# A change to a kernel

A Trainium2 kernel in Tile for eight cores. Each change is traced through the code before it is run; then its result is given, and at the end why.

## The inputs

From the reference program:

~~~python
kernel_name = 'mk_macaron_d1_jaxref_r4_7e7b45'
_drawn_inputs = setup_float32
def setup_float32(seed: int=0):
    np.random.seed(seed)
    _w = jnp.asarray
    def _L0_attn_setup():
        import jax, jax.numpy as jnp
        import numpy as np
        DT = 0.01
        DAMP_MIN = 0.0005
        BATCH, SEQ, D_IN, N_STATE = (16, 512, 256, 128)
        key = jax.random.key(0)
        k1, k2, k3, k4, k5 = jax.random.split(key, 5)
        u = jax.random.normal(k1, (BATCH, SEQ, D_IN), jnp.float32)
        A_real = jnp.minimum(jax.random.normal(k2, (N_STATE,), jnp.float32) * 0.1 - DAMP_MIN, -DAMP_MIN)
        A_imag = jax.random.normal(k3, (N_STATE,), jnp.float32)
        B = jax.random.normal(k4, (N_STATE, D_IN), jnp.float32) * 0.02
        C = jax.random.normal(k5, (D_IN, N_STATE), jnp.float32) * 0.02
        return {'u': u, 'A_real': A_real, 'A_imag': A_imag, 'B': B, 'C': C}
    _L0_attn_in = _L0_attn_setup()
    def _L0_ffn_setup():
        import jax, jax.numpy as jnp
        import numpy as np
        B, S, D, E, F = (2, 512, 256, 8, 1024)
        key = jax.random.key(0)
        ks = jax.random.split(key, 4)
        return {'hidden_states': jax.random.normal(ks[0], (B, S, D), dtype=jnp.float32), 'Wr': jax.random.normal(ks[1], (D, E), dtype=jnp.float32) * (1.0 / np.sqrt(D)), 'W1': jax.random.normal(ks[2], (E, D, F), dtype=jnp.float32) * (1.0 / np.sqrt(D)), 'b1': jnp.zeros((E, F), dtype=jnp.float32), 'W2': jax.random.normal(ks[3], (E, F, D), dtype=jnp.float32) * (1.0 / np.sqrt(F)), 'b2': jnp.zeros((E, D), dtype=jnp.float32)}
    _L0_ffn_in = _L0_ffn_setup()
    _d = {'L0_attn_u': _L0_attn_in['u'], 'L0_attn_A_real': _L0_attn_in['A_real'], 'L0_attn_A_imag': _L0_attn_in['A_imag'], 'L0_attn_B': _L0_attn_in['B'], 'L0_attn_C': _L0_attn_in['C'], 'L0_ffn_Wr': _L0_ffn_in['Wr'], 'L0_ffn_W1': _L0_ffn_in['W1'], 'L0_ffn_b1': _L0_ffn_in['b1'], 'L0_ffn_W2': _L0_ffn_in['W2'], 'L0_ffn_b2': _L0_ffn_in['b2']}
    _x0 = _d['L0_attn_u']
    _d['L0_attn_u'] = jax.random.normal(jax.random.fold_in(jax.random.key(0), 1), (1, 4096, 256), dtype=_x0.dtype)
    del _x0
    return _d
def setup_float32(seed=0):
    import zlib
    import numpy as np
    out = dict(_drawn_inputs(seed))
    spreads = {'L0_ffn_b1': (0.0, 0.279), 'L0_ffn_b2': (0.0, 0.1)}
    factors = {}
    for name, (base, spread) in spreads.items():
        noise = np.random.default_rng([zlib.crc32(name.encode()), seed]).standard_normal(out[name].shape)
        drawn = base * np.exp(spread * noise) if base else spread * noise
        out[name] = jnp.asarray(drawn.astype(out[name].dtype))
    for name, factor in factors.items():
        out[name] = (out[name] * factor).astype(out[name].dtype)
    return out
def setup_inputs():
    return {k: jnp.asarray(v).astype(jnp.bfloat16) for k, v in setup_float32(0).items()}
~~~

## The kernel

This version passes the check below.

~~~python
import math
from concourse import mybir
import concourse.bass as bass
from concourse.libnrt import PhysicalAddress, get_dma_mask_from_physical, logical_to_physical_core_id
F32 = mybir.dt.float32
BF16 = mybir.dt.bfloat16
F16 = mybir.dt.float16
ALU = mybir.AluOpType
ACTF = mybir.ActivationFunctionType
AX = mybir.AxisListType
E = 8
CAP = 64
BIG = 1024.0
def input_shard_spec():
    return {"L0_attn_u": (None, ("core_a", "core_b", "hbm"), None)}
class K:
    def __init__(self, tc, ins, outs, const, work, psum):
        self.tc, self.nc, self.ins, self.outs = tc, tc.nc, ins, outs
        self.c, self.w, self.ps = const, work, psum
    def bank(self, name, shape=None, dtype=F32, tag="h"):
        shape = shape or [128, 512]
        return self.ps.tile(shape, dtype, name=name, tag=tag)
    def loads(self):
        nc, c, ins = self.nc, self.c, self.ins
        self.x = c.tile([128, 4, 256], BF16, name="x")
        nc.sync.dma_start(out=self.x[:], in_=ins["L0_attn_u"][0].rearrange("(p j) d -> p j d", j=4))
        self.wr = c.tile([128, 2, 8], BF16, name="wr")
        nc.scalar.dma_start(out=self.wr[:], in_=ins["L0_ffn_Wr"].rearrange("(k p) e -> p k e", p=128))
        self.bmat = c.tile([128, 256], BF16, name="bmat")
        self.cmat = c.tile([128, 2, 128], BF16, name="cmat")
        self.b1r = c.tile([64, 128], BF16, name="b1r")
        self.ari = c.tile([128, 2], BF16, name="ari")
        nc.scalar.dma_start(out=self.ari[:, 0:1], in_=ins["L0_attn_A_real"].rearrange("(n o) -> n o", o=1))
        nc.scalar.dma_start(out=self.ari[:, 1:2], in_=ins["L0_attn_A_imag"].rearrange("(n o) -> n o", o=1))
        nc.scalar.dma_start(out=self.b1r[:], in_=ins["L0_ffn_b1"].rearrange("e (k p) -> (e k) p", p=128))
        self.w1 = c.tile([128, 8, 2, 1024], BF16, name="w1")
        self.w2 = c.tile([128, 8, 8, 256], BF16, name="w2")
        self.b2 = c.tile([8, 256], BF16, name="b2")
        nc.scalar.dma_start(out=self.b2[:], in_=ins["L0_ffn_b2"][:, :])
        for e in range(E):
            nc.sync.dma_start(out=self.w1[:, e], in_=ins["L0_ffn_W1"][e].rearrange("(k p) f -> p k f", p=128))
            nc.sync.dma_start(out=self.w2[:, e], in_=ins["L0_ffn_W2"][e].rearrange("(k p) d -> p k d", p=128))
            if e == 3:
                nc.scalar.dma_start(out=self.bmat[:], in_=ins["L0_attn_B"][:, :])
                nc.scalar.dma_start(out=self.cmat[:], in_=ins["L0_attn_C"].rearrange("(k p) n -> p k n", p=128))
    def consts(self):
        nc, c = self.nc, self.c
        warm = c.tile([128, 1], F32, name="warm")
        nc.vector.memset(warm[:], 0.0)
        nc.scalar.activation(out=warm[:], in_=warm[:], func=ACTF.Gelu)
        self.ident = c.tile([128, 128], BF16, name="ident")
        nc.gpsimd.memset(self.ident[:], 1.0)
        nc.gpsimd.affine_select(out=self.ident[:], in_=self.ident[:], compare_op=ALU.is_equal, fill=0.0,
                                base=0, pattern=[[-1, 128]], channel_multiplier=1)
        self.ltri = c.tile([128, 128], BF16, name="ltri")
        nc.gpsimd.memset(self.ltri[:], 1.0)
        nc.gpsimd.affine_select(out=self.ltri[:], in_=self.ltri[:], compare_op=ALU.is_gt, fill=0.0,
                                base=0, pattern=[[1, 128]], channel_multiplier=-1)
        self.ones = c.tile([128, 128], BF16, name="ones")
        nc.vector.memset(self.ones[:], 1.0)
        self.ones16 = c.tile([128, 64], F16, name="ones16")
        nc.vector.memset(self.ones16[:], 1.0)
        self.ident16 = c.tile([128, 128], F16, name="ident16")
        nc.vector.tensor_copy(out=self.ident16[:], in_=self.ident[:])
        self.iota = c.tile([128, 512], F16, name="iota")
        nc.gpsimd.iota(self.iota[:], pattern=[[256, 8], [1, 64]], base=0, channel_multiplier=0,
                       allow_small_or_imprecise_dtypes=True)
        self.e256 = c.tile([1, 4, 8], BF16, name="e256")
        nc.gpsimd.iota(self.e256[:], pattern=[[0, 4], [256, 8]], base=0, channel_multiplier=0,
                       allow_small_or_imprecise_dtypes=True)
        self.rev = c.tile([128, 8], F32, name="rev")
        nc.gpsimd.iota(self.rev[:], pattern=[[-1, 8]], base=8, channel_multiplier=0,
                       allow_small_or_imprecise_dtypes=True)
        self.ptsc = c.tile([128, 8], F32, name="ptsc")
        for s in range(2):
            nc.gpsimd.iota(self.ptsc[64 * s:64 * s + 64, :], pattern=[[256, 8]], base=0, channel_multiplier=1,
                           allow_small_or_imprecise_dtypes=True)
        self.mhalf = c.tile([128, 4], F32, name="mhalf")
        nc.gpsimd.memset(self.mhalf[:], -0.5)
        sps = self.bank("sps", [128, 8], tag="m")
        for k in range(2):
            nc.tensor.matmul(sps[:], lhsT=self.ones[:], rhs=self.wr[:, k, :], start=(k == 0), stop=(k == 1))
        ssum = c.tile([128, 8], F32, name="ssum")
        nc.vector.tensor_scalar(out=ssum[:], in0=sps[:], scalar1=-1.0 / 256, scalar2=None, op0=ALU.mult)
        self.wrc = c.tile([128, 2, 10], F32, name="wrc")
        nc.vector.memset(self.wrc[:, :, 8], -1.0 / 256)
        nc.vector.memset(self.wrc[:, :, 9], -1.0 / 4096)
        nc.vector.tensor_tensor(out=self.wrc[:, :, 0:8], in0=self.wr[:], in1=ssum[:].unsqueeze(1).to_broadcast([128, 2, 8]), op=ALU.add)
        self.wrh = c.tile([128, 2, 2, 10], BF16, name="wrh")
        nc.vector.tensor_copy(out=self.wrh[:, 0], in_=self.wrc[:])
        nc.vector.tensor_tensor(out=self.wrh[:, 1], in0=self.wrc[:], in1=self.wrh[:, 0], op=ALU.subtract)
    def consts2(self):
        nc, c = self.nc, self.c
        bps = self.bank("bps", [128, 64], BF16, tag="m")
        nc.tensor.transpose(bps[:], self.b1r[:], self.ident[0:64, 0:64])
        self.b1 = c.tile([128, 8, 8], F32, name="b1")
        nc.vector.tensor_copy(out=self.b1[:].rearrange("p e k -> p (e k)"), in_=bps[:])
    def consts3(self):
        nc, c = self.nc, self.c
        self.bt = c.tile([128, 2, 128], BF16, name="bt")
        self.ct = c.tile([128, 266], BF16, name="ct")
        tp = self.bank("tpb", [128, 2, 2, 128], BF16, tag="m")
        for k in range(2):
            nc.tensor.transpose(tp[:, 0, k], self.bmat[:, k * 128:(k + 1) * 128], self.ident[:])
            nc.tensor.transpose(tp[:, 1, k], self.cmat[:, k, :], self.ident[:])
        nc.scalar.copy(out=self.bt[:], in_=tp[:, 0])
        nc.scalar.copy(out=self.ct[:, 0:256].rearrange("p (k d) -> p k d", k=2), in_=tp[:, 1])
    def consts4(self):
        nc = self.nc
        cw = self.bank("cw", [128, 10], tag="m")
        for i in range(4):
            nc.tensor.matmul(cw[:], lhsT=self.cmat[:, i % 2, :], rhs=self.wrh[:, i // 2, i % 2, :], start=(i == 0), stop=(i == 3))
        nc.scalar.copy(out=self.ct[:, 256:266], in_=cw[:])
    def tables(self):
        nc, c = self.nc, self.c
        g = nc.gpsimd
        TT = lambda o, a, b, op: g.tensor_tensor(out=o, in0=a, in1=b, op=op)
        t = lambda n, *w: c.tile([128, *(w or (1,))], F32, name=n)
        cneg1, chalf = t("cneg1"), t("chalf")
        g.memset(cneg1[:], -1.0)
        g.memset(chalf[:], 0.5)
        z = t("z", 2)
        g.tensor_scalar(out=z[:], in0=self.ari[:], scalar1=0.005, scalar2=0.0, op0=ALU.mult, op1=ALU.add)
        zr, zi = z[:, 0:1], z[:, 1:2]
        mp, sq, den, rden = t("mp", 2), t("sq", 2), t("den"), t("rden")
        g.tensor_scalar(out=mp[:, 0:1], in0=zr, scalar1=-1.0, scalar2=1.0, op0=ALU.mult, op1=ALU.add)
        g.tensor_scalar(out=mp[:, 1:2], in0=zr, scalar1=1.0, scalar2=1.0, op0=ALU.mult, op1=ALU.add)
        omz, opz = mp[:, 0:1], mp[:, 1:2]
        TT(sq[:, 0:1], omz, omz, ALU.mult)
        TT(sq[:, 1:2], zi, zi, ALU.mult)
        TT(den[:], sq[:, 0:1], sq[:, 1:2], ALU.add)
        TT(rden[:], den[:], cneg1[:], ALU.pow)
        a, be, tmp = t("a", 2), t("be", 2), t("tmp", 2)
        TT(tmp[:, 0:1], opz, omz, ALU.mult)
        TT(tmp[:, 0:1], tmp[:, 0:1], sq[:, 1:2], ALU.subtract)
        TT(tmp[:, 1:2], zi, zi, ALU.add)
        TT(a[:], tmp[:], rden[:].to_broadcast([128, 2]), ALU.mult)
        TT(be[:, 0:1], omz, rden[:], ALU.mult)
        TT(be[:, 1:2], zi, rden[:], ALU.mult)
        g.tensor_scalar(out=be[:], in0=be[:], scalar1=0.1, scalar2=0.0, op0=ALU.mult, op1=ALU.add)
        self.nbi = t("nbi")
        g.tensor_scalar(out=self.nbi[:], in0=be[:, 1:2], scalar1=-1.0, scalar2=0.0, op0=ALU.mult, op1=ALU.add)
        self.be = be
        a2, r2, self.r, rr = t("a2", 2), t("r2"), t("r"), t("rr")
        TT(a2[:], a[:], a[:], ALU.mult)
        TT(r2[:], a2[:, 0:1], a2[:, 1:2], ALU.add)
        g.tensor_scalar(out=r2[:], in0=r2[:], scalar1=1e-30, scalar2=0.0, op0=ALU.max, op1=ALU.add)
        TT(self.r[:], r2[:], chalf[:], ALU.pow)
        TT(rr[:], self.r[:], cneg1[:], ALU.pow)
        self.a, self.rr = a, rr
    def cmul(self, eng, out, x, p, L, s=""):
        t = lambda n, *w: self.c.tile([128, *w], F32, name=n + s, tag=n + s)
        s1, s2, pm = t("s1", 2, 256), t("s2", 2, 256), t("pm", 2, 1)
        eng.tensor_scalar(out=pm[:, 0], in0=p[:, 1], scalar1=-1.0, scalar2=0.0, op0=ALU.mult, op1=ALU.add)
        eng.tensor_copy(out=pm[:, 1], in_=p[:, 1])
        eng.tensor_tensor(out=s1[:, :, 0:L], in0=x, in1=p[:, 0:1].to_broadcast([128, 2, L]), op=ALU.mult)
        eng.tensor_tensor(out=s2[:, :, 0:L], in0=x[:, ::-1], in1=pm[:].to_broadcast([128, 2, L]), op=ALU.mult)
        eng.tensor_tensor(out=out, in0=s1[:, :, 0:L], in1=s2[:, :, 0:L], op=ALU.add)
    def tables_b(self):
        nc, c = self.nc, self.c
        g = nc.gpsimd
        TT = lambda o, a, b, op: g.tensor_tensor(out=o, in0=a, in1=b, op=op)
        t = lambda n, *w: c.tile([128, *(w or (1,))], F32, name=n)
        self.u, self.rt = t("u", 2, 513), t("rt", 513)
        u, rt = self.u, self.rt
        g.memset(u[:, 0, 0:1], 1.0)
        g.memset(u[:, 1, 0:1], 0.0)
        g.memset(rt[:, 0:1], 1.0)
        TT(u[:, :, 1], self.a[:], self.rr[:].to_broadcast([128, 2]), ALU.mult)
        g.tensor_copy(out=rt[:, 1:2], in_=self.r[:])
        L = 1
        while L < 512:
            lo, hi = slice(1, L + 1), slice(L + 1, 2 * L + 1)
            self.cmul(g, u[:, :, hi], u[:, :, lo], u[:, :, L:L + 1], L)
            TT(rt[:, hi], rt[:, lo], rt[:, L:L + 1].to_broadcast([128, L]), ALU.mult)
            L *= 2
        self.at = c.tile([128, 2, 513], BF16, name="at")
        TT(self.at[:], u[:], rt[:].unsqueeze(1).to_broadcast([128, 2, 513]), ALU.mult)
    def tables_d(self):
        nc, c = self.nc, self.c
        g = nc.gpsimd
        TT = lambda o, a, b, op: g.tensor_tensor(out=o, in0=a, in1=b, op=op)
        t = lambda n, *w: c.tile([128, *(w or (1,))], F32, name=n)
        u, rt, be = self.u, self.rt, self.be
        cmul = lambda *a: self.cmul(g, *a)
        cr, A0, A1, A2, A4 = t("cr", 2, 16), t("A0", 2, 1), t("A1", 2, 1), t("A2", 2, 1), t("A4", 2, 1)
        g.memset(cr[:], 0.0)
        g.tensor_copy(out=cr[:, :, 7], in_=be[:])
        TT(A0[:, :, 0], u[:, :, 256], rt[:, 256:257].to_broadcast([128, 2]), ALU.mult)
        cmul(A1[:], A0[:], A0[:], 1)
        cmul(cr[:, :, 6:7], cr[:, :, 7:8], A1[:], 1)
        cmul(A2[:], A1[:], A1[:], 1)
        cmul(cr[:, :, 4:6], cr[:, :, 6:8], A2[:], 2)
        cmul(A4[:], A2[:], A2[:], 1)
        cmul(cr[:, :, 0:4], cr[:, :, 4:8], A4[:], 4)
        sel, seln = t("sel", 2, 8), t("seln", 8)
        g.tensor_copy(out=sel[:], in_=cr[:, :, bass.ds(8 - self.pid, 8)])
        g.tensor_scalar(out=seln[:], in0=sel[:, 1], scalar1=-1.0, scalar2=0.0, op0=ALU.mult, op1=ALU.add)
        self.wa, self.wb = t("wa", 8, 2), t("wb", 8, 2)
        g.tensor_copy(out=self.wa[:, :, 0], in_=sel[:, 0])
        g.tensor_copy(out=self.wa[:, :, 1], in_=seln[:])
        g.tensor_copy(out=self.wb[:, :, 0], in_=seln[:])
        g.tensor_scalar(out=self.wb[:, :, 1], in0=sel[:, 0], scalar1=-1.0, scalar2=0.0, op0=ALU.mult, op1=ALU.add)
    def tables_late(self):
        nc, c = self.nc, self.c
        self.ub = c.tile([128, 2, 512], F32, name="ub")
        self.ubt = c.tile([128, 2, 512], F32, name="ubt")
        ui = self.u[:, 1, 0:512]
        nc.scalar.activation(out=self.ubt[:, 0], in_=ui, func=ACTF.Copy, scale=self.nbi[:])
        nc.scalar.activation(out=self.ubt[:, 1], in_=ui, func=ACTF.Copy, scale=self.be[:, 0:1])
    def tables_ub(self):
        for i in range(2):
            self.nc.vector.scalar_tensor_tensor(out=self.ub[:, i], in0=self.u[:, 0, 0:512], scalar=self.be[:, i:i + 1], in1=self.ubt[:, i],
                                                op0=ALU.mult, op1=ALU.add)
    def tables_rev(self):
        self.atv = self.c.tile([128, 2, 4, 128], BF16, name="atv")
        for i in range(2):
            self.nc.scalar.copy(out=self.atv[:, i], in_=self.at[:, i, 0:512][:, ::-1].rearrange("n (p j) -> n j p", j=4))
    def tables_kt(self):
        nc = self.nc
        self.kt = self.c.tile([128, 2, 4, 128], BF16, name="kt")
        tp = self.bank("tpk", [128, 2, 4, 128], BF16, tag="m")
        for i in range(2):
            for j in range(4):
                nc.tensor.transpose(tp[:, i, j], self.atv[:, i, j], self.ident[:])
        nc.scalar.copy(out=self.kt[:], in_=tp[:])
    def rstd_of(self, var, s, n):
        g = self.nc.gpsimd
        rstd = self.w.tile([128, n], F32, name=f"rstd{s}")
        ve = self.w.tile([128, n], F32, name=f"ve{s}")
        g.tensor_scalar(out=ve[:], in0=var, scalar1=1e-5, scalar2=0.0, op0=ALU.add, op1=ALU.add)
        g.tensor_tensor(out=rstd[:], in0=ve[:], in1=self.mhalf[:, 0:n], op=ALU.pow)
        return rstd
    def xj(self, j):
        return self.acc[j // 2][:, j % 2]
    def add_x(self):
        nc = self.nc
        self.acc = [self.bank(f"acc{h}", [128, 2, 256], tag=f"acc{h}") for h in range(2)]
        for j in range(4):
            nc.tensor.matmul(self.xj(j), lhsT=self.ident[:], rhs=self.x[:, j], start=(j % 2 == 0), stop=False, skip_group_check=True)
    def first_logits(self):
        nc = self.nc
        lps = self.bank("lps1", [128, 4, 10], tag="m")
        xt = self.transpose_tokens(self.x, "r1")
        for j in range(4):
            for i in range(4):
                nc.tensor.matmul(lps[:, j], lhsT=xt[:, i % 2, j], rhs=self.wrh[:, i // 2, i % 2, :], start=(i == 0), stop=(i == 3))
        return lps
    def transpose_tokens(self, x, s):
        nc = self.nc
        xt = self.w.tile([128, 2, 4, 128], BF16, name=f"xt{s}")
        for k in range(2):
            tp = self.bank(f"tx{s}{k}", [128, 4, 128], BF16)
            for j in range(4):
                nc.tensor.transpose(tp[:, j], x[:, j, k * 128:(k + 1) * 128], self.ident[:])
            if k:
                nc.scalar.copy(out=xt[:, k], in_=tp[:])
            else:
                nc.vector.tensor_copy(out=xt[:, k], in_=tp[:])
        return xt
    def ffn(self, lps, s, hook, mid):
        nc, w = self.nc, self.w
        V = nc.vector
        b3 = lambda ap: ap.unsqueeze(2).to_broadcast([128, 4, 8])
        be_ = lambda ap: ap.unsqueeze(1).to_broadcast([128, 4, 8])
        t8 = lambda n, dt=F32: w.tile([128, 4, 8], dt, name=f"{n}{s}")
        t4 = lambda n: w.tile([128, 4], F32, name=f"{n}{s}")
        lg = lps[:, :, 0:8]
        src = self.xj if s == 2 else (lambda j: self.x[:, j])
        nm = w.tile([128, 4, 2], F32, name=f"nm{s}")
        V.tensor_copy(out=nm[:], in_=lps[:, :, 8:10])
        mx = t4("mx")
        V.tensor_reduce(out=mx[:], in_=lg, axis=AX.X, op=ALU.max)
        d, oh = t8("d"), t8("oh", BF16)
        V.tensor_tensor(out=d[:], in0=lg, in1=b3(mx[:]), op=ALU.subtract)
        key, km = t8("key"), t4("km")
        V.scalar_tensor_tensor(out=key[:], in0=d[:], scalar=0.0, in1=be_(self.rev[:]), op0=ALU.is_ge, op1=ALU.mult)
        V.tensor_reduce(out=km[:], in_=key[:], axis=AX.X, op=ALU.max)
        V.tensor_tensor(out=oh[:], in0=key[:], in1=b3(km[:]), op=ALU.is_equal)
        var = w.tile([128, 4, 2], F32, name=f"var{s}")
        junk = w.tile([128, 256], BF16, name=f"junk{s}")
        for j in (2, 3):
            nc.scalar.activation(out=junk[:], in_=src(j), func=ACTF.Square, bias=nm[:, j, 1:2], scale=1.0 / 16, accum_out=var[:, j, 1:2])
        rstd = [None, self.rstd_of(var[:, 2:4, 1], f"f{s}1", 2)]
        st = w.tile([128, 2, 6], F32, name=f"stf{s}")
        for j in range(2):
            V.bn_stats(out=st[:, j], in_=src(j))
            V.bn_aggr(out=var[:, j], in_=st[:, j])
        rstd[0] = self.rstd_of(var[:, 0:2, 1], f"f{s}0", 2)
        mid()
        xc = w.tile([128, 4, 256], BF16, name=f"xc{s}")
        for j in (2, 3, 0, 1):
            nc.scalar.activation(out=xc[:, j], in_=src(j), func=ACTF.Identity, bias=nm[:, j, 0:1])
        pps = self.bank(f"pps{s}", [128, 4, 8], tag="y")
        ohv = oh[:].rearrange("p (s j) e -> p s j e", j=2)
        pv = pps[:].rearrange("p (s j) e -> p s j e", j=2)
        nc.tensor.matmul(pps[:], lhsT=self.ones[0:1, :], rhs=self.e256[:], start=True, stop=False, skip_group_check=True)
        nc.tensor.matmul(pps[:], lhsT=self.ltri[:], rhs=oh[:], start=False, stop=False, skip_group_check=True)
        nc.tensor.matmul(pv[:, :, 1, :], lhsT=self.ones[:], rhs=ohv[:, :, 0, :], start=False, stop=True, skip_group_check=True)
        pe, col = t8("pe"), t4("col")
        V.tensor_tensor(out=pe[:], in0=pps[:], in1=oh[:], op=ALU.mult)
        V.tensor_reduce(out=col[:], in_=pe[:], axis=AX.X, op=ALU.add)
        P = w.tile([128, 4, 512], F16, name=f"P{s}", tag="P")
        xg = w.tile([128, 2, 8, 2, 64], BF16, name=f"xg{s}", tag="xg")
        gps = {}
        for h in (1, 0):
            for j in (2 * h, 2 * h + 1):
                V.tensor_scalar(out=P[:, j], in0=self.iota[:], scalar1=col[:, j:j + 1], scalar2=rstd[h][:, j % 2:j % 2 + 1], op0=ALU.is_equal, op1=ALU.mult)
            for k in range(2):
                gps[h, k] = self.bank(f"gps{s}{h}{k}")
                for j in range(2):
                    nc.tensor.matmul(gps[h, k][:], lhsT=xc[:, 2 * h + j, k * 128:(k + 1) * 128], rhs=P[:, 2 * h + j, :],
                                     start=(j == 0), stop=(j == 1))
        th, num, dn, p05 = t8("th"), t8("num"), t8("dn"), t4("p05")
        for h in range(2):
            V.tensor_tensor(out=th[:, 2 * h:2 * h + 2], in0=d[:, 2 * h:2 * h + 2], in1=rstd[h][:].unsqueeze(2).to_broadcast([128, 2, 8]), op=ALU.mult)
        for h in (1, 0):
            V.tensor_copy(out=xg[:, 0, :, h, :], in_=gps[h, 0][:].rearrange("p (e r) -> p e r", r=64))
            nc.scalar.copy(out=xg[:, 1, :, h, :], in_=gps[h, 1][:].rearrange("p (e r) -> p e r", r=64))
        PT = w.tile([128, 8, 256], BF16, name=f"PT{s}", tag="PT")
        oht = w.tile([8, 4, 128], BF16, name=f"oht{s}")
        ctb = w.tile([128, 2, 256], F16, name=f"ctb{s}")
        nc.scalar.activation(out=th[:], in_=th[:], func=ACTF.Tanh, scale=0.5)
        ctp = self.bank(f"ctp{s}", [128, 2, 2, 128], tag="m")
        dgs = [[w.tile([128, 128], F16, name=f"dg{s}{i}{j}") for j in range(4)] for i in range(2)]
        ohp = t8("ohp", BF16)
        def weights1():
            V.tensor_scalar(out=num[:], in0=th[:], scalar1=1.0, scalar2=None, op0=ALU.add)
            V.tensor_scalar(out=dn[:], in0=th[:], scalar1=-1.0, scalar2=1.0, op0=ALU.mult, op1=ALU.add)
            V.reciprocal(out=dn[:], in_=dn[:])
            V.tensor_tensor(out=num[:], in0=num[:], in1=dn[:], op=ALU.mult)
            V.tensor_reduce(out=p05[:], in_=num[:], axis=AX.X, op=ALU.add)
            V.tensor_scalar(out=p05[:], in0=p05[:], scalar1=2.0, scalar2=None, op0=ALU.mult)
            V.reciprocal(out=p05[:], in_=p05[:])
            V.tensor_tensor(out=ohp[:], in0=oh[:], in1=b3(p05[:]), op=ALU.mult)
        def weights2():
            for i, v in enumerate((col, p05)):
                for j in range(4):
                    V.tensor_scalar(out=dgs[i][j][:], in0=self.ident16[:], scalar1=v[:, j:j + 1], scalar2=None, op0=ALU.mult)
        def weights3():
            for i in range(2):
                for j in range(4):
                    h = j // 2
                    nc.tensor.matmul(ctp[64 * h:64 * h + 64, i, j % 2], lhsT=self.ones16[:], rhs=dgs[i][j][:], start=True, stop=True)
            nc.scalar.copy(out=ctb[:].rearrange("p i t -> p (i t)"), in_=ctp[:].rearrange("p i j t -> p (i j t)"))
        def weights4():
            otp = self.bank(f"otp{s}", [8, 4, 128], BF16, tag="m")
            for j in range(4):
                nc.tensor.transpose(otp[:, j], ohp[:, j], self.ident[:])
            nc.scalar.copy(out=oht[:], in_=otp[:])
        ysb = w.tile([128, 8, 256], BF16, name=f"ysb{s}", tag="ysb")
        hts = {}
        def slots(e):
            V.scalar_tensor_tensor(out=PT[:, e], in0=ctb[:, 0], scalar=self.ptsc[:, e:e + 1], in1=ctb[:, 1], op0=ALU.is_equal, op1=ALU.mult)
        def up(e):
            hb = w.tile([128, 8, 128], BF16, name=f"hb{s}{e}", tag="hb")
            ht = w.tile([128, 8, 128], BF16, name=f"ht{s}{e}", tag="ht")
            hts[e] = ht
            for q in range(2):
                hp = self.bank(f"hp{s}{e}{q}", [128, 4, 128])
                for f in range(4):
                    for k in range(2):
                        ff = 4 * q + f
                        nc.tensor.matmul(hp[:, f], lhsT=self.w1[:, e, k, ff * 128:(ff + 1) * 128],
                                         rhs=xg[:, k, e].rearrange("p s r -> p (s r)"), start=(k == 0), stop=(k == 1))
                V.tensor_tensor(out=hb[:, 4 * q:4 * q + 4], in0=hp[:],
                                in1=self.b1[:, e, 4 * q:4 * q + 4].unsqueeze(2).to_broadcast([128, 4, 128]), op=ALU.add)
                nc.scalar.activation(out=ht[:, 4 * q:4 * q + 4], in_=hb[:, 4 * q:4 * q + 4], func=ACTF.Gelu)
        def down(e):
            ht = hts.pop(e)
            yp = self.bank(f"yp{s}{e}", [128, 256], tag="y")
            for f in range(8):
                nc.tensor.matmul(yp[:], lhsT=ht[:, f], rhs=self.w2[:, e, f], start=(f == 0), stop=(f == 7))
            nc.scalar.copy(out=ysb[:, e], in_=yp[:])
        def back(e, hs):
            for j in range(2):
                for h in hs:
                    nc.tensor.matmul(self.acc[h][:, j], lhsT=PT[64 * h:64 * h + 64, e, j * 128:(j + 1) * 128],
                                     rhs=ysb[64 * h:64 * h + 64, e], start=False, stop=(e == 7), skip_group_check=True)
        todo = {0: weights1, 1: weights2, 2: weights3, 3: weights4}
        for e in range(E):
            up(e)
            if e >= 1:
                down(e - 1)
            if e in todo:
                todo[e]()
            if e == 5:
                for j in range(4):
                    nc.tensor.matmul(self.xj(j), lhsT=oht[:, j], rhs=self.b2[:], start=False, stop=False, skip_group_check=True)
            if e >= 4:
                slots(2 * e - 8)
                slots(2 * e - 7)
            hook(e)
        for e in range(6):
            back(e, (0, 1))
        down(7)
        for h in range(2):
            back(6, (h,))
            back(7, (h,))
    def ssm(self):
        nc, w, tc = self.nc, self.w, self.tc
        V = nc.vector
        xn = w.tile([128, 4, 256], BF16, name="xns")
        st = w.tile([128, 4, 6], F32, name="sts")
        mv = [w.tile([128, 2, 2], F32, name=f"mv{h}") for h in range(2)]
        nmr = [w.tile([128, 2], F32, name=f"nmrs{h}") for h in range(2)]
        rstd = [None, None]
        def stats(j):
            V.bn_stats(out=st[:, j], in_=self.xj(j))
            V.bn_aggr(out=mv[j // 2][:, j % 2], in_=st[:, j])
        def shift(h):
            V.scalar_tensor_tensor(out=nmr[h][:], in0=mv[h][:, :, 0], scalar=-1.0, in1=rstd[h][:], op0=ALU.mult, op1=ALU.mult)
        x1 = w.tile([128, 4, 256], F32, name="x1")
        xhl = w.tile([128, 2, 4, 256], BF16, name="xhl")
        def copies(h):
            nc.scalar.copy(out=x1[:, 2 * h:2 * h + 2], in_=self.acc[h][:])
            nc.scalar.copy(out=xhl[:, 0, 2 * h:2 * h + 2], in_=self.acc[h][:])
        stats(0)
        stats(1)
        copies(1)
        rstd[0] = self.rstd_of(mv[0][:, :, 1], "s0", 2)
        stats(2)
        stats(3)
        copies(0)
        rstd[1] = self.rstd_of(mv[1][:, :, 1], "s1", 2)
        shift(0)
        for j in range(2):
            nc.scalar.activation(out=xn[:, j], in_=self.xj(j), func=ACTF.Identity, bias=nmr[0][:, j:j + 1], scale=rstd[0][:, j:j + 1])
        shift(1)
        for j in range(2):
            V.tensor_scalar(out=xn[:, 2 + j], in0=self.xj(2 + j), scalar1=rstd[1][:, j:j + 1], scalar2=nmr[1][:, j:j + 1], op0=ALU.mult, op1=ALU.add)
        self.tables_ub()
        for h in range(2):
            nc.gpsimd.tensor_tensor(out=xhl[:, 1, 2 * h:2 * h + 2], in0=x1[:, 2 * h:2 * h + 2], in1=xhl[:, 0, 2 * h:2 * h + 2], op=ALU.subtract)
        gp = self.bank("gp", [128, 2, 256], tag="y")
        tx = [self.bank(f"txs{k}", [128, 4, 128], BF16) for k in range(2)]
        for j in range(4):
            for i in range(2):
                nc.tensor.matmul(gp[:, i], lhsT=self.kt[:, i, j], rhs=xn[:, j], start=(j == 0 and i == 0), stop=(j == 3), skip_group_check=True)
            if j < 2:
                for k in range(2):
                    nc.tensor.transpose(tx[k][:, j], xn[:, j, k * 128:(k + 1) * 128], self.ident[:])
        for k in range(2):
            for j in range(2, 4):
                nc.tensor.transpose(tx[k][:, j], xn[:, j, k * 128:(k + 1) * 128], self.ident[:])
        es = w.tile([128, 2], F32, name="es")
        ej = w.tile([128, 256], F32, name="ej")
        for i in range(2):
            V.scalar_tensor_tensor(out=ej[:], in0=gp[:, i], scalar=1.0, in1=self.bmat[:], op0=ALU.mult, op1=ALU.mult,
                                   accum_out=es[:, i:i + 1])
        xt = w.tile([128, 2, 4, 128], BF16, name="xts")
        nc.scalar.copy(out=xt[:, 0], in_=tx[0][:])
        V.tensor_copy(out=xt[:, 1], in_=tx[1][:])
        wps = [self.bank(f"wp{i}", [128, 4, 128]) for i in range(2)]
        for i, k in ((0, 0), (0, 1), (1, 0), (1, 1)):
            wp = wps[1 - i]
            nc.tensor.matmul(wp[:].rearrange("n j p -> n (j p)"), lhsT=self.bt[:, k], rhs=xt[:, k].rearrange("d j p -> d (j p)"),
                             start=(k == 0), stop=(k == 1))
        every = w.tile([128, 8, 2], F32, name="every")
        with tc.collective(replica_groups=[list(range(8))], shared_outs=[every[:]], sems=1) as cc:
            (recv,) = cc.sems
            cc.remote_dma_broadcast_einops(every[:], es[:], remote_sem=recv, repeat="R p f -> S p R f")
            cc.wait_inc(recv, 16, acquire=[every[:]])
        tv = lambda ap: ap.rearrange("n (p j) -> n p j", j=4)
        hc = w.tile([128, 2, 512], BF16, name="hc")
        v = [w.tile([128, 512], F32, name=f"v{i}") for i in range(2)]
        g = [w.tile([128, 512], F32, name=f"g{i}") for i in range(2)]
        wsb = w.tile([128, 4, 128], F32, name="wsb")
        nc.scalar.copy(out=wsb[:], in_=wps[1][:])
        nc.gpsimd.tensor_tensor(out=tv(v[1][:]), in0=wsb[:].rearrange("n j p -> n p j"), in1=tv(self.u[:, 1, 0:512]), op=ALU.mult)
        V.tensor_tensor(out=tv(v[0][:]), in0=wps[0][:].rearrange("n j p -> n p j"), in1=tv(self.u[:, 0, 0:512]), op=ALU.mult)
        for i in range(2):
            V.tensor_tensor_scan(out=g[i][:], data0=self.r[:].to_broadcast([128, 512]), data1=v[i][:], initial=0.0,
                                 op0=ALU.mult, op1=ALU.add)
            V.tensor_tensor(out=hc[:, i], in0=g[i][:], in1=self.ub[:, i], op=ALU.mult)
        xhlt = w.tile([128, 2, 2, 4, 128], BF16, name="xhlt")
        for i in range(2):
            tp = self.bank(f"tx1{i}", [128, 2, 4, 128], BF16)
            for k in range(2):
                for j in range(4):
                    nc.tensor.transpose(tp[:, k, j], xhl[:, i, j, k * 128:(k + 1) * 128], self.ident[:])
            nc.scalar.copy(out=xhlt[:, i], in_=tp[:])
        lps = self.bank("lps2", [128, 4, 10], tag="m")
        for j in range(4):
            for n, (i, q, k) in enumerate((i, q, k) for i, q in ((0, 0), (0, 1), (1, 0)) for k in range(2)):
                nc.tensor.matmul(lps[:, j], lhsT=xhlt[:, i, k, j], rhs=self.wrh[:, q, k], start=(j == 0 and n == 0), stop=False, skip_group_check=True)
        for i in range(2):
            for o, cs in ((lambda j: lps[:, j], slice(256, 266)), (self.xj, slice(0, 256))):
                for j in range(4):
                    nc.tensor.matmul(o(j), lhsT=hc[:, i, j:512:4], rhs=self.ct[:, cs], start=False, stop=False, skip_group_check=True)
        hin = w.tile([128, 2], F32, name="hin")
        hj = w.tile([128, 16], F32, name="hj")
        for i, wt in enumerate((self.wa, self.wb)):
            V.scalar_tensor_tensor(out=hj[:], in0=every[:].rearrange("n c i -> n (c i)"), scalar=1.0,
                                   in1=wt[:].rearrange("n c i -> n (c i)"), op0=ALU.mult, op1=ALU.mult, accum_out=hin[:, i:i + 1])
        cts = w.tile([128, 2, 266], BF16, name="cts")
        V.tensor_scalar(out=cts[:, 0], in0=self.ct[:], scalar1=hin[:, 0:1], scalar2=None, op0=ALU.mult)
        nc.scalar.mul(out=cts[:, 1], in_=self.ct[:], mul=hin[:, 1:2])
        for j in range(4):
            for i in range(2):
                nc.tensor.matmul(lps[:, j], lhsT=self.at[:, i, 1 + j:513:4], rhs=cts[:, i, 256:266], start=False, stop=(i == 1), skip_group_check=True)
        for j in range(4):
            for i in range(2):
                nc.tensor.matmul(self.xj(j), lhsT=self.at[:, i, 1 + j:513:4], rhs=cts[:, i, 0:256], start=False, stop=False, skip_group_check=True)
        return lps
    def finish(self):
        nc, tc = self.nc, self.tc
        res = [self.c.tile([128, 2, 256], BF16, name=f"res{h}") for h in range(2)]
        every = [self.c.tile([128, 8, 512], BF16, name=f"allout{h}") for h in range(2)]
        out = self.outs[0][0].rearrange("(r p h j) d -> h p r (j d)", r=8, p=128, h=2)
        for h in range(2):
            if h:
                nc.vector.tensor_copy(out=res[h][:], in_=self.acc[h][:])
            else:
                nc.scalar.copy(out=res[h][:], in_=self.acc[h][:])
        with tc.collective(replica_groups=[list(range(8))], shared_outs=[e[:] for e in every], sems=2) as cc:
            for arm in tc.SwitchCoreId([mybir.EngineType.Pool], n=128):
                rank = arm.logical % 8
                root = logical_to_physical_core_id(arm.logical - rank, 0, trn_type="TRN2")
                pa = PhysicalAddress.from_phys(root)
                if rank:
                    for h in range(2):
                        cc.remote_dma(every[h][:, rank], res[h][:].rearrange("p j d -> p (j d)"), remote_sem=cc.sems[h],
                                      pid=pa.pnc, routing_id=pa.rid,
                                      dma_engine_mask=get_dma_mask_from_physical(arm.pa.phys, root))
                else:
                    cc.wait_entry_barrier(synchronizes=[e[:] for e in every])
                    incs = sum(bin(get_dma_mask_from_physical(logical_to_physical_core_id(arm.logical + r, 0, trn_type="TRN2"), root)).count("1")
                               for r in range(1, 8))
                    for h in range(2):
                        cc.wait_inc(cc.sems[h], incs, acquire=[every[h][:]])
        with tc.If(self.spid == 0):
            for h in range(2):
                nc.sync.dma_start(out=out[h, :, 0], in_=res[h][:].rearrange("p j d -> p (j d)"))
            for h in range(2):
                nc.sync.dma_start(out=out[h, :, 1:8], in_=every[h][:, 1:8])
def kernel(tc, ins, outs):
    with tc.sbuf_pool(name="const", bufs=1) as const, tc.sbuf_pool(name="work", bufs=1) as work, \
            tc.psum_pool(name="psum", bufs=1) as psum:
        orig = work.tile
        def wtile(shape, dtype, name=None, tag=None):
            return orig(shape, dtype, name=name, tag=tag or name, bufs={"hb": 2, "ht": 3}.get(tag, 1))
        class W: tile = staticmethod(wtile)
        porig = psum.tile
        def ptile(shape, dtype, name=None, tag=None):
            return porig(shape, dtype, name=name, tag=tag, bufs={"h": 4}.get(tag, 1))
        class PS: tile = staticmethod(ptile)
        k = K(tc, ins, outs, const, W, PS)
        k.spid = tc.nc.sync.partition_id()
        k.pid = tc.nc.gpsimd.partition_id()
        k.loads()
        k.consts()
        k.consts2()
        lps = k.first_logits()
        k.add_x()
        ET = mybir.EngineType
        def hook(e):
            if e == 4:
                k.consts3()
            if e == 5:
                k.consts4()
            if e == 6:
                k.tables_rev()
                k.tables_late()
            if e == 7:
                k.tables_kt()
        def mid():
            k.tables_b()
            k.tables_d()
        with tc.manual_schedule(engines={ET.PE, ET.DVE, ET.Activation, ET.Pool}):
            k.tables()
            k.ffn(lps, 1, hook, mid)
            lps = k.ssm()
            k.ffn(lps, 2, lambda e: None, lambda: None)
        k.finish()
~~~

## The check

Each version is built for the chip and then run in the instruction-level simulator with its race detector on. The run must end, and the outputs must be finite and agree with the reference within bounds. A version can fail by a data race, a semaphore race, a deadlock, NaN or inf, wrong values, a read of memory that it has not written, or a refusal by the build. The simulator fills memory that was never written with NaN and refuses most reads of bytes that still belong to an earlier tile. Tile gives a tile its slot at its first write; tiles of one tag take their slots in the order in which the code first writes them, while other ready work may be reordered; a deadlock over slots is found when the kernel is built. The race detector takes semaphore waits and drains, with what follows from them, as order. Queue order serves between TensorE's matmuls and transposes, except in the row-tile case below; on another engine it does not order a compute instruction's write after an earlier compute instruction's read, whatever the distance. It also counts as data races, when nothing orders them, two engines on one PSUM bank and 32-partition quadrant, reads included; two matmuls from different row tiles of one tiling mode into one bank and quadrant; and two Pool instructions in which different Q7 cores both read or both write the same 16 partitions, the cores being counted from each operand's start partition. A wait on an engine's compute instruction covers its earlier compute instructions. Most reads of SBUF or PSUM bytes last written under another tensor's name are refused, padding included.

## Change 1, to the kernel above

~~~diff
--- before.py
+++ after.py
@@ -40,7 +40,7 @@
         for e in range(E):
             nc.sync.dma_start(out=self.w1[:, e], in_=ins["L0_ffn_W1"][e].rearrange("(k p) f -> p k f", p=128))
             nc.sync.dma_start(out=self.w2[:, e], in_=ins["L0_ffn_W2"][e].rearrange("(k p) d -> p k d", p=128))
-            if e == 3:
+            if e == 1:
                 nc.scalar.dma_start(out=self.bmat[:], in_=ins["L0_attn_B"][:, :])
                 nc.scalar.dma_start(out=self.cmat[:], in_=ins["L0_attn_C"].rearrange("(k p) n -> p k n", p=128))
     def consts(self):
@@ -58,6 +58,8 @@
                                 base=0, pattern=[[1, 128]], channel_multiplier=-1)
         self.ones = c.tile([128, 128], BF16, name="ones")
         nc.vector.memset(self.ones[:], 1.0)
+        self.idle = c.tile([128, 512], BF16, name="idle")
+        nc.vector.memset(self.idle[:], 0.0)
         self.ones16 = c.tile([128, 64], F16, name="ones16")
         nc.vector.memset(self.ones16[:], 1.0)
         self.ident16 = c.tile([128, 128], F16, name="ident16")
@@ -89,6 +91,10 @@
         self.wrh = c.tile([128, 2, 2, 10], BF16, name="wrh")
         nc.vector.tensor_copy(out=self.wrh[:, 0], in_=self.wrc[:])
         nc.vector.tensor_tensor(out=self.wrh[:, 1], in0=self.wrc[:], in1=self.wrh[:, 0], op=ALU.subtract)
+    def warm(self, n):
+        for _ in range(n):
+            t = self.bank("idle_out")
+            self.nc.tensor.matmul(t[:], lhsT=self.ones[:], rhs=self.idle[:], start=True, stop=True)
     def consts2(self):
         nc, c = self.nc, self.c
         bps = self.bank("bps", [128, 64], BF16, tag="m")
@@ -130,6 +136,14 @@
         TT(sq[:, 1:2], zi, zi, ALU.mult)
         TT(den[:], sq[:, 0:1], sq[:, 1:2], ALU.add)
         TT(rden[:], den[:], cneg1[:], ALU.pow)
+        self.tab = (z, mp, sq, rden, cneg1, chalf)
+    def tables_a(self):
+        nc, c = self.nc, self.c
+        g = nc.gpsimd
+        TT = lambda o, a, b, op: g.tensor_tensor(out=o, in0=a, in1=b, op=op)
+        t = lambda n, *w: c.tile([128, *(w or (1,))], F32, name=n)
+        z, mp, sq, rden, cneg1, chalf = self.tab
+        zi, omz, opz = z[:, 1:2], mp[:, 0:1], mp[:, 1:2]
         a, be, tmp = t("a", 2), t("be", 2), t("tmp", 2)
         TT(tmp[:, 0:1], opz, omz, ALU.mult)
         TT(tmp[:, 0:1], tmp[:, 0:1], sq[:, 1:2], ALU.subtract)
@@ -295,8 +309,10 @@
         ohv = oh[:].rearrange("p (s j) e -> p s j e", j=2)
         pv = pps[:].rearrange("p (s j) e -> p s j e", j=2)
         nc.tensor.matmul(pps[:], lhsT=self.ones[0:1, :], rhs=self.e256[:], start=True, stop=False, skip_group_check=True)
+        self.warm(2 if s == 1 else 0)
         nc.tensor.matmul(pps[:], lhsT=self.ltri[:], rhs=oh[:], start=False, stop=False, skip_group_check=True)
         nc.tensor.matmul(pv[:, :, 1, :], lhsT=self.ones[:], rhs=ohv[:, :, 0, :], start=False, stop=True, skip_group_check=True)
+        self.warm(3)
         pe, col = t8("pe"), t4("col")
         V.tensor_tensor(out=pe[:], in0=pps[:], in1=oh[:], op=ALU.mult)
         V.tensor_reduce(out=col[:], in_=pe[:], axis=AX.X, op=ALU.add)
@@ -377,19 +393,18 @@
                 for h in hs:
                     nc.tensor.matmul(self.acc[h][:, j], lhsT=PT[64 * h:64 * h + 64, e, j * 128:(j + 1) * 128],
                                      rhs=ysb[64 * h:64 * h + 64, e], start=False, stop=(e == 7), skip_group_check=True)
-        todo = {0: weights1, 1: weights2, 2: weights3, 3: weights4}
+        todo = {2: weights1, 3: weights2, 4: weights3, 5: weights4}
         for e in range(E):
             up(e)
             if e >= 1:
                 down(e - 1)
             if e in todo:
                 todo[e]()
-            if e == 5:
+            if e == 6:
                 for j in range(4):
                     nc.tensor.matmul(self.xj(j), lhsT=oht[:, j], rhs=self.b2[:], start=False, stop=False, skip_group_check=True)
-            if e >= 4:
-                slots(2 * e - 8)
-                slots(2 * e - 7)
+            for q in {5: (0, 1), 6: (2, 3, 4), 7: (5, 6, 7)}.get(e, ()):
+                slots(q)
             hook(e)
         for e in range(6):
             back(e, (0, 1))
@@ -412,45 +427,43 @@
             V.scalar_tensor_tensor(out=nmr[h][:], in0=mv[h][:, :, 0], scalar=-1.0, in1=rstd[h][:], op0=ALU.mult, op1=ALU.mult)
         x1 = w.tile([128, 4, 256], F32, name="x1")
         xhl = w.tile([128, 2, 4, 256], BF16, name="xhl")
-        def copies(h):
-            nc.scalar.copy(out=x1[:, 2 * h:2 * h + 2], in_=self.acc[h][:])
-            nc.scalar.copy(out=xhl[:, 0, 2 * h:2 * h + 2], in_=self.acc[h][:])
-        stats(0)
-        stats(1)
-        copies(1)
-        rstd[0] = self.rstd_of(mv[0][:, :, 1], "s0", 2)
-        stats(2)
-        stats(3)
-        copies(0)
-        rstd[1] = self.rstd_of(mv[1][:, :, 1], "s1", 2)
+        for h in range(2):
+            stats(2 * h)
+            stats(2 * h + 1)
+            rstd[h] = self.rstd_of(mv[h][:, :, 1], f"s{h}", 2)
+        nc.scalar.copy(out=x1[:, 2:4], in_=self.acc[1][:])
+        nc.scalar.copy(out=x1[:, 0:2], in_=self.acc[0][:])
         shift(0)
         for j in range(2):
             nc.scalar.activation(out=xn[:, j], in_=self.xj(j), func=ACTF.Identity, bias=nmr[0][:, j:j + 1], scale=rstd[0][:, j:j + 1])
         shift(1)
         for j in range(2):
             V.tensor_scalar(out=xn[:, 2 + j], in0=self.xj(2 + j), scalar1=rstd[1][:, j:j + 1], scalar2=nmr[1][:, j:j + 1], op0=ALU.mult, op1=ALU.add)
-        self.tables_ub()
+        nc.scalar.copy(out=xhl[:, 0], in_=x1[:])
         for h in range(2):
             nc.gpsimd.tensor_tensor(out=xhl[:, 1, 2 * h:2 * h + 2], in0=x1[:, 2 * h:2 * h + 2], in1=xhl[:, 0, 2 * h:2 * h + 2], op=ALU.subtract)
+        self.warm(8)
         gp = self.bank("gp", [128, 2, 256], tag="y")
         tx = [self.bank(f"txs{k}", [128, 4, 128], BF16) for k in range(2)]
-        for j in range(4):
-            for i in range(2):
-                nc.tensor.matmul(gp[:, i], lhsT=self.kt[:, i, j], rhs=xn[:, j], start=(j == 0 and i == 0), stop=(j == 3), skip_group_check=True)
-            if j < 2:
-                for k in range(2):
-                    nc.tensor.transpose(tx[k][:, j], xn[:, j, k * 128:(k + 1) * 128], self.ident[:])
-        for k in range(2):
-            for j in range(2, 4):
-                nc.tensor.transpose(tx[k][:, j], xn[:, j, k * 128:(k + 1) * 128], self.ident[:])
+        G = lambda j: [nc.tensor.matmul(gp[:, i], lhsT=self.kt[:, i, j], rhs=xn[:, j], start=(j == 0 and i == 0), stop=(j == 3), skip_group_check=True)
+                       for i in range(2)]
+        T = lambda j: [nc.tensor.transpose(tx[k][:, j], xn[:, j, k * 128:(k + 1) * 128], self.ident[:]) for k in range(2)]
+        G(0)
+        T(0)
+        G(1)
+        T(1)
+        T(2)
+        G(2)
+        T(3)
+        G(3)
         es = w.tile([128, 2], F32, name="es")
         ej = w.tile([128, 256], F32, name="ej")
-        for i in range(2):
-            V.scalar_tensor_tensor(out=ej[:], in0=gp[:, i], scalar=1.0, in1=self.bmat[:], op0=ALU.mult, op1=ALU.mult,
-                                   accum_out=es[:, i:i + 1])
         xt = w.tile([128, 2, 4, 128], BF16, name="xts")
         nc.scalar.copy(out=xt[:, 0], in_=tx[0][:])
         V.tensor_copy(out=xt[:, 1], in_=tx[1][:])
+        for i in range(2):
+            V.scalar_tensor_tensor(out=ej[:], in0=gp[:, i], scalar=1.0, in1=self.bmat[:], op0=ALU.mult, op1=ALU.mult,
+                                   accum_out=es[:, i:i + 1])
         wps = [self.bank(f"wp{i}", [128, 4, 128]) for i in range(2)]
         for i, k in ((0, 0), (0, 1), (1, 0), (1, 1)):
             wp = wps[1 - i]
@@ -473,6 +486,7 @@
             V.tensor_tensor_scan(out=g[i][:], data0=self.r[:].to_broadcast([128, 512]), data1=v[i][:], initial=0.0,
                                  op0=ALU.mult, op1=ALU.add)
             V.tensor_tensor(out=hc[:, i], in0=g[i][:], in1=self.ub[:, i], op=ALU.mult)
+        self.warm(4)
         xhlt = w.tile([128, 2, 2, 4, 128], BF16, name="xhlt")
         for i in range(2):
             tp = self.bank(f"tx1{i}", [128, 2, 4, 128], BF16)
@@ -484,7 +498,10 @@
         for j in range(4):
             for n, (i, q, k) in enumerate((i, q, k) for i, q in ((0, 0), (0, 1), (1, 0)) for k in range(2)):
                 nc.tensor.matmul(lps[:, j], lhsT=xhlt[:, i, k, j], rhs=self.wrh[:, q, k], start=(j == 0 and n == 0), stop=False, skip_group_check=True)
-        for i in range(2):
+        self.warm(2)
+        for i in range(2):
+            if i:
+                self.warm(5)
             for o, cs in ((lambda j: lps[:, j], slice(256, 266)), (self.xj, slice(0, 256))):
                 for j in range(4):
                     nc.tensor.matmul(o(j), lhsT=hc[:, i, j:512:4], rhs=self.ct[:, cs], start=False, stop=False, skip_group_check=True)
@@ -499,41 +516,40 @@
         for j in range(4):
             for i in range(2):
                 nc.tensor.matmul(lps[:, j], lhsT=self.at[:, i, 1 + j:513:4], rhs=cts[:, i, 256:266], start=False, stop=(i == 1), skip_group_check=True)
-        for j in range(4):
+        for j in (2, 3, 0, 1):
             for i in range(2):
                 nc.tensor.matmul(self.xj(j), lhsT=self.at[:, i, 1 + j:513:4], rhs=cts[:, i, 0:256], start=False, stop=False, skip_group_check=True)
         return lps
     def finish(self):
         nc, tc = self.nc, self.tc
-        res = [self.c.tile([128, 2, 256], BF16, name=f"res{h}") for h in range(2)]
-        every = [self.c.tile([128, 8, 512], BF16, name=f"allout{h}") for h in range(2)]
-        out = self.outs[0][0].rearrange("(r p h j) d -> h p r (j d)", r=8, p=128, h=2)
-        for h in range(2):
-            if h:
-                nc.vector.tensor_copy(out=res[h][:], in_=self.acc[h][:])
+        res = [self.c.tile([128, 256], BF16, name=f"res{j}") for j in range(4)]
+        every = [self.c.tile([128, 8, 256], BF16, name=f"allout{j}") for j in range(4)]
+        out = self.outs[0][0].rearrange("(r p j) d -> j p r d", r=8, p=128)
+        for j in range(4):
+            if j < 2:
+                nc.scalar.copy(out=res[j][:], in_=self.xj(j))
             else:
-                nc.scalar.copy(out=res[h][:], in_=self.acc[h][:])
-        with tc.collective(replica_groups=[list(range(8))], shared_outs=[e[:] for e in every], sems=2) as cc:
+                nc.vector.tensor_copy(out=res[j][:], in_=self.xj(j))
+        with tc.collective(replica_groups=[list(range(8))], shared_outs=[e[:] for e in every], sems=4) as cc:
             for arm in tc.SwitchCoreId([mybir.EngineType.Pool], n=128):
                 rank = arm.logical % 8
                 root = logical_to_physical_core_id(arm.logical - rank, 0, trn_type="TRN2")
                 pa = PhysicalAddress.from_phys(root)
                 if rank:
-                    for h in range(2):
-                        cc.remote_dma(every[h][:, rank], res[h][:].rearrange("p j d -> p (j d)"), remote_sem=cc.sems[h],
-                                      pid=pa.pnc, routing_id=pa.rid,
+                    for j in range(4):
+                        cc.remote_dma(every[j][:, rank], res[j][:], remote_sem=cc.sems[j], pid=pa.pnc, routing_id=pa.rid,
                                       dma_engine_mask=get_dma_mask_from_physical(arm.pa.phys, root))
                 else:
                     cc.wait_entry_barrier(synchronizes=[e[:] for e in every])
                     incs = sum(bin(get_dma_mask_from_physical(logical_to_physical_core_id(arm.logical + r, 0, trn_type="TRN2"), root)).count("1")
                                for r in range(1, 8))
-                    for h in range(2):
-                        cc.wait_inc(cc.sems[h], incs, acquire=[every[h][:]])
+                    for j in range(4):
+                        cc.wait_inc(cc.sems[j], incs, acquire=[every[j][:]])
         with tc.If(self.spid == 0):
-            for h in range(2):
-                nc.sync.dma_start(out=out[h, :, 0], in_=res[h][:].rearrange("p j d -> p (j d)"))
-            for h in range(2):
-                nc.sync.dma_start(out=out[h, :, 1:8], in_=every[h][:, 1:8])
+            for j in range(4):
+                nc.sync.dma_start(out=out[j, :, 0], in_=res[j][:])
+            for j in range(4):
+                nc.sync.dma_start(out=out[j, :, 1:8], in_=every[j][:, 1:8])
 def kernel(tc, ins, outs):
     with tc.sbuf_pool(name="const", bufs=1) as const, tc.sbuf_pool(name="work", bufs=1) as work, \
             tc.psum_pool(name="psum", bufs=1) as psum:
@@ -550,24 +566,27 @@
         k.pid = tc.nc.gpsimd.partition_id()
         k.loads()
         k.consts()
-        k.consts2()
-        lps = k.first_logits()
-        k.add_x()
         ET = mybir.EngineType
         def hook(e):
-            if e == 4:
+            if e == 2:
                 k.consts3()
-            if e == 5:
+            if e == 3:
                 k.consts4()
             if e == 6:
                 k.tables_rev()
                 k.tables_late()
             if e == 7:
                 k.tables_kt()
+                k.tables_ub()
         def mid():
+            k.tables_a()
             k.tables_b()
             k.tables_d()
         with tc.manual_schedule(engines={ET.PE, ET.DVE, ET.Activation, ET.Pool}):
+            k.warm(4)
+            lps = k.first_logits()
+            k.add_x()
+            k.consts2()
             k.tables()
             k.ffn(lps, 1, hook, mid)
             lps = k.ssm()
~~~

### Trace

**1. Hunks, in order.**
- `loads`: `bmat` and `cmat` DMAs issue at `e == 1` on the scalar queue.
- `consts`: new SBUF tile `idle` [128, 512] BF16, memset on VectorE.
- New `warm(n)`: n matmuls of `ones` by `idle` into `idle_out`, tag `h` (4 slots), never read.
- `tables` is split. `tables_a` takes over from `a, be, tmp` on and runs from `mid()`.
- `ffn`: `warm` calls around the `pps` matmuls; `todo` moves to e = 2..5, the b2 matmuls to 6, `slots` to 5, 6, 7.
- `ssm`: copies reordered, `xhl[:, 0]` taken from `x1`, G/T order of matmuls and transposes, es after xt, extra `warm`, j order (2, 3, 0, 1).
- `finish`: four `res` and `allout` tiles, four semaphores.
- `kernel`: `consts2`, `first_logits`, `add_x` move into `manual_schedule`, with `consts2` now last of the three; hooks at 2 and 3; `tables_ub` at 7.

**2. Do the DMAs at e == 1 alter any data?** The destinations are the same tiles and the readers come later (`consts3`, `consts4`). Tile makes the semaphores. It closes there.

**3. `idle` and `warm`.** Is `idle` written before its first read? `nc.vector.memset(self.idle[:], 0.0)` covers all 512 columns, in `consts`, ahead of `k.warm(4)`. The matmul has K = 128, M = 128 and N = 512 fp32, which is one 2 KiB bank. `ones` is [128, 128] BF16, so the operands are legal. The `idle_out` tile has no reader, so it is free once its own matmul is done. The banks are h 4, m 1, y 1, acc0 and acc1, eight in all, unchanged. The local tile `warm` in `consts` does not collide with the method.

**4. The split of the tables.** `tables_a` reads `z, mp, sq, rden, cneg1, chalf` from `self.tab` and rebuilds `zi, omz, opz`. It sets `self.be, self.nbi, self.r, self.a, self.rr`. `mid()` calls it before `tables_b` reads `self.a` and `tables_d` reads `self.be`. `tables_late` at e = 6 reads `nbi` later still. All names exist before they are read.

**5. The move of `consts2`.** Which tag do its banks take? `bps = self.bank("bps", ..., tag="m")`, and `ptile` gives bufs 1 for `m`. `first_logits` has `lps = self.bank("lps1", [128, 4, 10], tag="m")`. Both share the single `m` slot.

Before the change the order of first writes was sps, bps, lps1. `bps` had its only reader, the copy to `b1`, ahead of `lps1`, so it was free by then. Now the order is sps, lps1, bps.

The PE sequence by hand:
- four warm matmuls into `h`;
- eight transposes into txr10 and txr11, tag `h`;
- sixteen matmuls into `lps1`, which takes the `m` slot after `sps` is released by the `ssum` operation;
- four `add_x` matmuls into acc0 and acc1;
- `nc.tensor.transpose(bps[:], self.b1r[:], ...)`, the first write of `bps`, which needs the `m` slot.

When is `lps1` released? Its readers lie in `ffn(lps, 1, ...)`: `V.tensor_copy(out=nm[:], in_=lps[:, :, 8:10])`, the `tensor_reduce` to `mx` over `lg`, and the `tensor_tensor` subtract to `d`. All three run on VectorE, and the `bps` transpose must wait for the last of them.

**6. Can VectorE reach those three reads?** The DVE sequence in the manual section is:
- the txr10 copy in `transpose_tokens`;
- `nc.vector.tensor_copy(out=self.b1[:]..., in_=bps[:])` from `consts2`;
- then `ffn`: `nm`, `mx`, `d`.

`consts2()` is called before `ffn`, so the `b1` copy stands in front of `nm`. The copy waits for the `bps` transpose. That transpose waits for the `m` slot held by `lps1`. The slot waits for `nm`, `mx` and `d`, and these stand behind the copy. That is a cycle.

**7. Could a reorder break the cycle?** If VectorE were free to run `nm`, `mx` and `d` first, the slot would come free. The section is `tc.manual_schedule(engines={ET.PE, ET.DVE, ET.Activation, ET.Pool})`, which names both DVE and PE, and so by its wording keeps their code order. What it does inside is not printed; the finding rests on that reading. Could `bps` go ahead of `lps1`? Tiles of one tag are first written in code order, so it cannot. The Trainium skill's PSUM page gives eight banks per partition and all eight are taken, so no second `m` slot exists.

**8. The other uses of `m`.** With `todo` moved, the order in the first `ffn` is tpb (e = 2), cw (e = 3), ctp (first written in `weights3`, e = 4), otp (e = 5), tpk (e = 7). Each is emptied by a ScalarE copy that stands right after its writes. No later `m` write comes before those copies. In `ssm`, `lps2` follows `tpk`, and in the second `ffn` its reads precede `ctp`. These orders hold.

**9. Expert loop.** `slots(0)` and `slots(1)` at e = 5 read `ctb`, written at e = 4. At e = 6 slots 2, 3, 4 are built, and at e = 7 slots 5, 6, 7, so all eight PT entries exist before `back`. The b2 matmuls at e = 6 read `oht`, written at e = 5. `weights1` at e = 2 makes `p05` before `weights2` uses it at e = 3.

**10. `ssm`.** `xhl[:, 0]` comes from `x1`, both halves of which ScalarE has written, with the same rounding to BF16. GP: `start` is set only at j = 0, i = 0, and G(0) is issued first, so a single clear of the bank still opens the group. At `warm(4)` the tag `h` holds txs0, txs1, wp1 and wp0; the first two are released by the xt copies, which come earlier on their queues. `tables_ub` at e = 7 follows `tables_late` at e = 6.

**11. `finish`.** ScalarE reads acc0 and VectorE reads acc1, in different banks. Each `allout{j}` has its own semaphore, and the waits use the same `incs`. The output view `(r p j) d -> j p r d` with 8, 128 and 4 gives token r·512 + p·4 + j, matching the load's `(p j)`.

**12. Weighing.** The only fault found is the cycle of steps 5 and 6 on the single `m` slot: `bps` waits for `lps1`, whose readers stand behind the reader of `bps` on VectorE. With code order kept on PE and DVE it holds on every schedule, and the build should meet it before anything runs. The forecast is a deadlock over slots.

Verdict before the run: it deadlocks (chance of passing: 5 in 100).

### Result

The version deadlocked.

~~~text
concourse.bass_interp.DeadlockException: Deadlock detected!
Tile bps_226 (needed by I-227, InstMatmult from kernel.py::101) is waiting for a slot of tag 'm' of pool 'psum' (bufs=1); all of that tag's slots are held by lps1_190.
If the tiles on a line above must be live at the same time, raise bufs= for their tag or give some of them another tag.
Core 0, ins I-229, InstTensorCopy from kernel.py::103 deadlocked waiting for instruction I-227, InstMatmult from kernel.py::101 to complete in instruction I-229
Core 0, ins I-247, InstTensorCopy from kernel.py::285 deadlocked waiting for instruction I-229, InstTensorCopy from kernel.py::103 to start in instruction I-247
Core 0, ins I-249, InstTensorReduce from kernel.py::287 deadlocked waiting for instruction I-247, InstTensorCopy from kernel.py::285 to start in instruction I-249
Core 0, ins I-252, InstTensorTensor from kernel.py::289 deadlocked waiting for instruction I-249, InstTensorReduce from kernel.py::287 to complete in instruction I-252
Core 0, ins I-252, InstTensorTensor from kernel.py::289 deadlocked waiting for instruction I-247, InstTensorCopy from kernel.py::285 to start in instruction I-252
Core 0, ins I-255, InstTensorScalarPtr from kernel.py::291 deadlocked waiting for instruction I-252, InstTensorTensor from kernel.py::289 to complete in instruction I-255
Core 0, ins I-256, InstTensorReduce from kernel.py::292 deadlocked waiting for instruction I-255, InstTensorScalarPtr from kernel.py::291 to complete in instruction I-256
Core 0, ins I-257, InstTensorTensor from kernel.py::293 deadlocked waiting for instruction I-255, InstTensorScalarPtr from kernel.py::291 to complete in instruction I-257
Core 0, ins I-257, InstTensorTensor from kernel.py::293 deadlocked waiting for instruction I-256, InstTensorReduce from kernel.py::292 to complete in instruction I-257
Core 0, ins I-260, InstActivation from kernel.py::297
~~~

## Trying a fix

Steps 5 and 6 found it: I-227 is the bps transpose, refused the slot that lps1_190 holds, I-229 the b1 copy, and I-247, I-249 and I-252 the nm, mx and d reads. Tag y is empty there, so bps moves to it.

~~~diff
--- before.py
+++ after.py
@@ -98,5 +98,5 @@
     def consts2(self):
         nc, c = self.nc, self.c
-        bps = self.bank("bps", [128, 64], BF16, tag="m")
+        bps = self.bank("bps", [128, 64], BF16, tag="y")
         nc.tensor.transpose(bps[:], self.b1r[:], self.ident[0:64, 0:64])
         self.b1 = c.tile([128, 8, 8], F32, name="b1")
~~~

On tag y, bps is the first tile, so its transpose no longer waits for lps1. Its copy to b1 frees the slot before pps1, the next y tile, is written. The bank count stays eight, and consts2 keeps its new place. The m order becomes sps, lps1, tpb, cw, ctp, otp, tpk, lps2, then ctp and otp of the second ffn, each read out first. The risk left is a second fault in the untested ssm or finish hunks, which looks small. Chance of passing: 86 in 100.

The patched version passed the check.

The run confirms that `bps` on tag `y` removes the deadlock and that the moved hunks pass together; none was tested alone, and nothing ran on a chip. The patch cures the fault and keeps the new place of `consts2`. The first `pps` matmul of the first `ffn` now waits for the copy to `b1`. The code shows no other place to mend.

## Why change 1 failed

Tile's slot allocation decides the case: `ptile` gives tag `m` bufs 1 (`bufs={"h": 4}.get(tag, 1)`), and a tile keeps its slot until its last use is done. Before the change `consts2` ran ahead of `first_logits`, so the copy to `b1` had emptied `bps` before `lps1` needed the slot, and that copy waited for none of the three VectorE readers of `lps1`, as it does after the change.

On a chip. The build stops while the instructions are being ordered, so no program exists and nothing reaches a chip.

The trace in hindsight. The forecast of a deadlock over slots was right, and steps 5 and 6 decided it. Step 7 rested on a reading of `manual_schedule`, whose inside is not printed. The message bears that reading out for VectorE, where the copy to `nm` waits for the copy to `b1` "to start". Steps 8 to 11 concern places that the failing build did not test; the patched version leaves those lines alone and passed the check.

To carry over. When a change alters the order in which the tiles of one tag are first written, find each tile that must wait for a slot and list the uses of the tile that holds it. Check that none of these has to wait, by data, by an order kept on an engine or in any other way, for a write or a read of the waiting tile.
